# A change to a kernel

A Trainium2 kernel in Tile for eight cores. Each change is traced through the code before it is run; then its result is given, and at the end why.

## The inputs

From the reference program:

~~~python
kernel_name = 'mk_perceiver_d1_seqx_r4_888383'
~~~

The reference program's inputs, by name, type and shape, before any split over the cores:

~~~text
x: bfloat16 [8, 64, 512]
ctx_1024: bfloat16 [8, 1601, 256]
L0_xattn_Wq: bfloat16 [512, 2048]
L0_xattn_Wk: bfloat16 [256, 2048]
L0_xattn_Wv: bfloat16 [256, 2048]
L0_xattn_Wo: bfloat16 [2048, 512]
L0_xattn_gq: bfloat16 [128]
L0_xattn_gk: bfloat16 [128]
L0_attn_w_attn: bfloat16 [512, 1536]
L0_attn_b_attn: bfloat16 [1536]
L0_attn_w_proj: bfloat16 [512, 512]
L0_attn_b_proj: bfloat16 [512]
L0_ffn_w_gate_up: bfloat16 [4096, 512]
L0_ffn_w_proj: bfloat16 [512, 2048]
~~~

## The kernel

This version passes the check below.

~~~python
import concourse.bass as bass
import concourse.tile as tile
from concourse import mybir
from concourse.masks import make_identity
F32 = mybir.dt.float32
BF = mybir.dt.bfloat16
AF = mybir.ActivationFunctionType
ALU = mybir.AluOpType
AX = mybir.AxisListType
ALL = ("core_a", "core_b", "hbm")
NT = 13
NTOK = 1601
NG = 4
RLAST = NTOK - 12 * 128
def input_shard_spec():
    return {
        "x": (ALL, None, None),
        "ctx_1024": (ALL, None, None),
        "L0_ffn_w_gate_up": (ALL, None),
        "L0_ffn_w_proj": (None, ALL),
    }
def rows(t):
    return 128 if t < NT - 1 else RLAST
def kernel(tc, ins, outs):
    nc = tc.nc
    V, S, P, T, SY = nc.vector, nc.scalar, nc.gpsimd, nc.tensor, nc.sync
    out = outs[0]
    x, ctx = ins["x"], ins["ctx_1024"]
    S.preload_act_table_set("natural_log_exp_and_others")
    with tc.sbuf_pool(name="w", bufs=1) as w, tc.sbuf_pool(name="rot", bufs=2) as rot:
        early_cm = tc.sbuf_pool(name="early", bufs=1)
        early = early_cm.__enter__()
        ct = w.tile([128, NT, 256], BF, name="ct")
        wk = w.tile([128, 2, 2048], BF, name="wk")
        wq = early.tile([128, 4, 2048], BF, name="wq")
        wv = w.tile([128, 2, 2048], BF, name="wv")
        wo = w.tile([128, 16, 512], BF, name="wo")
        wa = w.tile([128, 4, 1536], BF, name="wa")
        wpa = w.tile([128, 4, 512], BF, name="wpa")
        wraw = early.tile([128, 3072], BF, name="wraw")
        xin = w.tile([128, 256], BF, name="xin")
        prow = w.tile([10, 128], BF, name="prow")
        bvB = w.tile([128, 256], BF, name="bvB")
        bpB = w.tile([128, 256], BF, name="bpB")
        wk_src = ins["L0_xattn_Wk"][:, :].rearrange("(k p) n -> p k n", p=128)
        wq_src = ins["L0_xattn_Wq"][:, :].rearrange("(k p) n -> p k n", p=128)
        def ld_wk(g):
            SY.dma_start(out=wk[:, :, g * 512:g * 512 + 512], in_=wk_src[:, :, g * 512:g * 512 + 512])
        def ld_wq(g):
            SY.dma_start(out=wq[:, :, g * 512:g * 512 + 512], in_=wq_src[:, :, g * 512:g * 512 + 512])
        def ld_ct(a, b):
            SY.dma_start(out=ct[:, a:b, :], in_=ctx[0, a * 128:b * 128, :].rearrange("(t p) c -> p t c", p=128))
        ld_ct(0, 4)
        ld_wk(0)
        for hf in range(2):
            S.dma_start(out=xin[hf * 64:hf * 64 + 64, :], in_=x[0, :, hf * 256:hf * 256 + 256])
        S.dma_start(out=prow[0:8, :], in_=ins["L0_attn_b_attn"][0:1024].rearrange("(r f) -> r f", f=128))
        S.dma_start(out=prow[8:9, :], in_=ins["L0_xattn_gq"][:].unsqueeze(0))
        S.dma_start(out=prow[9:10, :], in_=ins["L0_xattn_gk"][:].unsqueeze(0))
        ld_ct(4, 8)
        ld_ct(8, 12)
        SY.dma_start(out=ct[0:RLAST, 12, :], in_=ctx[0, 1536:1601, :])
        ld_wq(0)
        ld_wk(1)
        SY.dma_start(out=wraw[:, 0:2048].rearrange("p (r n) -> p r n", r=4), in_=ins["L0_ffn_w_gate_up"][:, :].rearrange("(r p) n -> p r n", p=128))
        SY.dma_start(out=wraw[:, 2048:3072].rearrange("p (r n) -> p r n", r=4), in_=ins["L0_ffn_w_proj"][:, :].rearrange("(r p) n -> p r n", p=128))
        ld_wq(1)
        ld_wk(2)
        ld_wq(2)
        ld_wk(3)
        ld_wq(3)
        SY.dma_start(out=wv[:], in_=ins["L0_xattn_Wv"][:, :].rearrange("(k p) n -> p k n", p=128))
        SY.dma_start(out=wo[:], in_=ins["L0_xattn_Wo"][:, :].rearrange("(k p) n -> p k n", p=128))
        SY.dma_start(out=wa[:], in_=ins["L0_attn_w_attn"][:, :].rearrange("(k p) n -> p k n", p=128))
        SY.dma_start(out=wpa[:], in_=ins["L0_attn_w_proj"][:, :].rearrange("(k p) n -> p k n", p=128))
        for hf in range(2):
            SY.dma_start(out=bvB[hf * 64:hf * 64 + 64, :], in_=ins["L0_attn_b_attn"][1024 + hf * 256:1280 + hf * 256].unsqueeze(0).broadcast_to([64, 256]))
            SY.dma_start(out=bpB[hf * 64:hf * 64 + 64, :], in_=ins["L0_attn_b_proj"][hf * 256:hf * 256 + 256].unsqueeze(0).broadcast_to([64, 256]))
        ident = w.tile([128, 128], BF, name="ident")
        identf = w.tile([128, 128], F32, name="identf")
        ones = w.tile([128, 128], BF, name="ones")
        pair = w.tile([128, 128], F32, name="pair")
        mask = w.tile([128, 64], F32, name="mask")
        eps5 = w.tile([128, 1], F32, name="eps5")
        epsf = w.tile([128, 1], F32, name="epsf")
        V.memset(ones[:], 1.0)
        V.memset(eps5[:], 1e-5)
        V.memset(epsf[:], 1.1920929e-07)
        make_identity(nc, identf[:])
        P.tensor_copy(ident[:], identf[:])
        V.tensor_scalar(pair[:, 0:64], identf[:, 0:64], 0.5, None, ALU.mult)
        V.scalar_tensor_tensor(pair[:, 0:64], identf[:, 64:128], 0.5, pair[:, 0:64], ALU.mult, ALU.add)
        V.tensor_copy(pair[:, 64:128], pair[:, 0:64])
        P.memset(mask[:], 0.0)
        for hf in range(2):
            P.affine_select(out=mask[hf * 64:hf * 64 + 64, :], in_=mask[hf * 64:hf * 64 + 64, :], compare_op=ALU.is_ge, fill=-1e30, base=0, pattern=[[-1, 64]], channel_multiplier=1)
        ctT = w.tile([128, 2, NT * 128], BF, name="ctT")
        pcol = w.tile([128, 10], F32, name="pcol")
        gvec = w.tile([128, 1], F32, name="gvec")
        X = w.tile([128, 256], F32, name="X")
        qT = w.tile([128, 16, 64], BF, name="qT")
        OT = w.tile([128, 16, 64], BF, name="OT")
        SH = w.tile([128, 3072], BF, name="SH")
        def layernorm_T(pool, src, tag):
            st = w.tile([128, 6], F32, name="st" + tag)
            mv = w.tile([128, 2], F32, name="mv" + tag)
            tot = w.tile([128, 3], F32, name="tot" + tag)
            xn = w.tile([128, 256], BF, name="xn" + tag)
            xT = w.tile([128, 2, 128], BF, name="xT" + tag)
            V.bn_stats(st[:], src)
            V.bn_aggr(mv[:], st[:])
            V.scalar_tensor_tensor(mv[:, 1:2], mv[:, 0:1], mv[:, 0:1], mv[:, 1:2], ALU.mult, ALU.add)
            ps = pool.tile([128, 2], F32, name="lnps" + tag, tag="K")
            T.matmul(ps[:], pair[:], mv[:], start=True, stop=True)
            V.tensor_copy(tot[:, 0:2], ps[:])
            V.tensor_tensor(tot[:, 2:3], tot[:, 0:1], tot[:, 0:1], ALU.mult)
            V.tensor_tensor(tot[:, 2:3], tot[:, 1:2], tot[:, 2:3], ALU.subtract)
            S.activation(tot[:, 2:3], tot[:, 2:3], AF.Ln, bias=eps5[:])
            S.activation(tot[:, 2:3], tot[:, 2:3], AF.Exp, scale=-0.5)
            V.tensor_scalar(xn[:], src, tot[:, 0:1], tot[:, 2:3], ALU.subtract, ALU.mult)
            pt = pool.tile([128, 2, 128], BF, name="lnpt" + tag, tag="K")
            for j in range(2):
                T.transpose(pt[:, j, :], xn[:, j * 128:j * 128 + 128], ident[:])
            V.tensor_copy(xT[:], pt[:])
            return xT
        with tc.psum_pool(name="pA", bufs=1) as pA, tc.manual_schedule(engines={mybir.EngineType.PE, mybir.EngineType.Activation, mybir.EngineType.DVE}):
            class KP:
                @staticmethod
                def tile(shape, dt, name, tag="K"):
                    return pA.tile(shape, dt, name=name, tag=tag, bufs=3)
            ss = pA.tile([128, NG, NT, 4], F32, name="ss")
            px = pA.tile([128, 256], F32, name="px")
            V.memset(ss[:], 1.0)
            V.tensor_copy(X[:], xin[:])
            def ctx_T(b):
                n = 4 if b < 3 else 1
                pt = KP.tile([128, 2, 512], BF, name="ctp")
                for t in range(n):
                    tt = b * 4 + t
                    for c in range(2):
                        T.transpose(pt[:, c, t * 128:t * 128 + rows(tt)], ct[0:rows(tt), tt, c * 128:c * 128 + 128], ident[0:rows(tt), 0:rows(tt)])
                ncol = 512 if b < 3 else RLAST
                V.tensor_copy(ctT[:, :, b * 512:b * 512 + ncol], pt[:, :, 0:ncol])
            NS = NG * 3
            kTs, kSs, kTt, kSt, prs, rks = {}, {}, {}, {}, {}, {}
            Ut, acc = {}, {}
            def gc(s):
                return s // 3, s % 3
            def k_unit(s, hh):
                g, c = gc(s)
                h = g * 4 + hh
                if hh == 0:
                    kTs[s] = rot.tile([128, 4, 512], BF, name="kT", bufs=3)
                    kSs[s] = rot.tile([128, 4, 512], BF, name="kS", bufs=2)
                ps = KP.tile([128, 512], F32, name="kps")
                for kt in range(2):
                    T.matmul(ps[:], wk[:, kt, h * 128:h * 128 + 128], ctT[:, kt, c * 512:c * 512 + 512], start=kt == 0, stop=kt == 1)
                S.activation(kSs[s][:, hh, :], ps[:], AF.Square)
                V.tensor_copy(kTs[s][:, hh, :], ps[:])
            def k_tail(g):
                kTt[g] = rot.tile([128, 4, RLAST], BF, name="kTt", bufs=2)
                kSt[g] = rot.tile([128, 4, RLAST], BF, name="kSt", bufs=2)
                ps = KP.tile([128, 4, RLAST], F32, name="kps4")
                for hh in range(4):
                    h = g * 4 + hh
                    for kt in range(2):
                        T.matmul(ps[:, hh, :], wk[:, kt, h * 128:h * 128 + 128], ctT[:, kt, 1536:NTOK], start=kt == 0, stop=kt == 1)
                S.activation(kSt[g][:], ps[:], AF.Square)
                V.tensor_copy(kTt[g][:], ps[:])
            def tiles(s):
                g, c = gc(s)
                return list(range(c * 4, c * 4 + (5 if c == 2 else 4)))
            def kslice(main, tail, s, t, hh):
                g, c = gc(s)
                if t == 12:
                    return tail[g][:, hh, :]
                return main[s][:, hh, (t % 4) * 128:(t % 4) * 128 + 128]
            def sumsq(s):
                g, c = gc(s)
                for t in tiles(s):
                    for hh in range(4):
                        T.matmul(ss[0:rows(t), g, t, hh:hh + 1], kslice(kSs, kSt, s, t, hh), ones[:, 0:1], start=True, stop=True)
            def rk_act(s):
                g, c = gc(s)
                n = len(tiles(s))
                rks[s] = rot.tile([128, 5, 4], F32, name="rk", bufs=3)
                S.activation(rks[s][:, 0:n], ss[:, g, c * 4:c * 4 + n], AF.Ln, bias=eps5[:], scale=1.0 / 128)
                S.activation(rks[s][:, 0:n], rks[s][:, 0:n], AF.Exp, scale=-0.5)
            sps = {}
            def score(s, j):
                g, c = gc(s)
                ts = [12] if j == 2 else [c * 4 + j * 2, c * 4 + j * 2 + 1]
                n, r = len(ts), rows(ts[0])
                if j == 0:
                    prs[s] = rot.tile([128, 5, 256], BF, name="pr", bufs=4)
                sc = pA.tile([128, 2, 4, 64], F32, name="sc", tag="sc", bufs=2)
                for u, t in enumerate(ts):
                    for hh in range(4):
                        T.matmul(sc[0:r, u, hh, :], kslice(kTs, kTt, s, t, hh), qT[:, g * 4 + hh, :], start=True, stop=True)
                sp = rot.tile([128, 2, 4, 64], F32, name="sp", bufs=3)
                V.tensor_tensor(sp[0:r, 0:n].rearrange("p u h q -> p (u h) q"), sc[0:r, 0:n].rearrange("p u h q -> p (u h) q"),
                                rks[s][0:r, j * 2:j * 2 + n, :].rearrange("p u h -> p (u h)").unsqueeze(2).broadcast_to([r, n * 4, 64]), ALU.mult)
                sps[s, j] = (sp, n, r)
            def expo(s, j):
                sp, n, r = sps[s, j]
                S.activation(prs[s][0:r, j * 2:j * 2 + n, :], sp[0:r, 0:n].rearrange("p u h q -> p u (h q)"), AF.Exp)
            def dens(s):
                g, c = gc(s)
                pr = prs[s]
                if c == 0:
                    acc[g] = rot.tile([128, 2, 256], F32, name="acc", bufs=2)
                    P.tensor_tensor(acc[g][:], pr[:, 0:2, :], pr[:, 2:4, :], ALU.add)
                else:
                    P.tensor_tensor(acc[g][:], acc[g][:], pr[:, 0:2, :], ALU.add)
                    P.tensor_tensor(acc[g][:], acc[g][:], pr[:, 2:4, :], ALU.add)
                if c == 2:
                    P.tensor_tensor(acc[g][0:RLAST, 0, :], acc[g][0:RLAST, 0, :], pr[0:RLAST, 4, :], ALU.add)
            def umm(s, j0, j1):
                g, c = gc(s)
                if c == 0 and j0 == 0:
                    Ut[g] = pA.tile([128, 2, 256], F32, name="U", tag="U", bufs=1)
                for j in range(j0, min(j1, len(tiles(s)))):
                    t = tiles(s)[j]
                    r = rows(t)
                    for c2 in range(2):
                        T.matmul(Ut[g][:, c2, :], ct[0:r, t, c2 * 128:c2 * 128 + 128], prs[s][0:r, j, :], start=t == 0 and c2 == 0, stop=t == NT - 1, skip_group_check=True)
            Usd, rbd = {}, {}
            def fin_a(g):
                Us = Usd[g] = rot.tile([128, 2, 256], BF, name="Us")
                V.tensor_copy(Us[:], Ut[g][:])
                ab = rot.tile([128, 256], BF, name="ab")
                P.tensor_tensor(ab[:], acc[g][:, 0, :], acc[g][:, 1, :], ALU.add)
                rb = KP.tile([128, 256], F32, name="rb")
                T.matmul(rb[:], ones[:], ab[:], start=True, stop=True)
                rbs = rbd[g] = rot.tile([128, 256], F32, name="rbs")
                S.activation(rbs[:], rb[:], AF.Ln)
                S.activation(rbs[:], rbs[:], AF.Exp, scale=-1.0)
            def fin_b(g):
                po = KP.tile([128, 4, 64], F32, name="po")
                for hh in range(4):
                    h = g * 4 + hh
                    for c in range(2):
                        T.matmul(po[:, hh, :], wv[:, c, h * 128:h * 128 + 128], Usd[g][:, c, hh * 64:hh * 64 + 64], start=c == 0, stop=c == 1)
                V.tensor_tensor(OT[:, g * 4:g * 4 + 4, :].rearrange("p h q -> p (h q)"), po[:].rearrange("p h q -> p (h q)"), rbd[g][:], ALU.mult)
            def fin_c(g):
                for hh in range(4):
                    h = g * 4 + hh
                    for hf in range(2):
                        T.matmul(px[hf * 64:hf * 64 + 64, :], OT[:, h, :], wo[:, h, hf * 256:hf * 256 + 256], start=h == 0, stop=h == 15)
            qd = {}
            def q_a(g):
                pq = KP.tile([128, 256], F32, name="pq")
                for hh in range(4):
                    h = g * 4 + hh
                    for kt in range(4):
                        T.matmul(pq[:, hh * 64:hh * 64 + 64], wq[:, kt, h * 128:h * 128 + 128], xT1[:, kt % 2, (kt // 2) * 64:(kt // 2) * 64 + 64], start=kt == 0, stop=kt == 3)
                qs = rot.tile([128, 256], BF, name="qs")
                qr = rot.tile([128, 256], F32, name="qr")
                S.activation(qs[:], pq[:], AF.Square)
                V.tensor_scalar(qr[:], pq[:], gvec[:], None, ALU.mult)
                qd[g] = (qs, qr)
            def q_b(g):
                qs, qr = qd[g]
                p2 = KP.tile([128, 256], F32, name="p2")
                T.matmul(p2[:], ones[:], qs[:], start=True, stop=True)
                lq = rot.tile([128, 256], F32, name="lq")
                S.activation(lq[:], p2[:], AF.Ln, bias=eps5[:], scale=1.0 / 128)
                S.activation(lq[:], lq[:], AF.Exp, scale=-0.5)
                V.tensor_tensor(qT[:, g * 4:g * 4 + 4, :].rearrange("p h q -> p (h q)"), qr[:], lq[:], ALU.mult)
            wr3 = wraw[:].rearrange("p (g e) -> p g e", e=64)
            sm = w.tile([128, 48], F32, name="sm")
            scb = w.tile([128, 48], BF, name="scb")
            rsc = w.tile([128, 48], F32, name="rsc")
            tq = early.tile([128, 3072], BF, name="tq")
            t2q = early.tile([128, 3072], BF, name="t2q")
            tq3 = tq[:].rearrange("p (g e) -> p g e", e=64)
            def quant_a(i):
                gs = slice(i * 12, i * 12 + 12)
                V.tensor_reduce(sm[:, gs], wr3[:, gs, :], AX.X, ALU.add, apply_absolute_value=True)
                if i == 3:
                    V.tensor_scalar(scb[:], sm[:], 1.0 / 64, 1e-8, ALU.mult, ALU.max)
                    V.reciprocal(rsc[:], scb[:])
                    for k in range(4):
                        ks = slice(k * 12, k * 12 + 12)
                        P.tensor_tensor(tq3[:, ks, :], wr3[:, ks, :], rsc[:, ks].unsqueeze(2).broadcast_to([128, 12, 64]), ALU.mult)
            def quant_b(i):
                cs = slice(i * 768, i * 768 + 768)
                ks = slice(i * 12, i * 12 + 12)
                V.tensor_scalar(t2q[:, cs], tq[:, cs], -0.5, -1.0, ALU.is_lt, ALU.mult)
                V.tensor_scalar(tq[:, cs], tq[:, cs], 0.5, None, ALU.is_gt)
                V.tensor_tensor(tq[:, cs], tq[:, cs], t2q[:, cs], ALU.add)
                P.tensor_tensor(tq3[:, ks, :], tq3[:, ks, :], scb[:, ks].unsqueeze(2).broadcast_to([128, 12, 64]), ALU.mult)
            def quant_T(b):
                pt = KP.tile([128, 8, 128], BF, name="wtp")
                for i in range(8):
                    if b < 2:
                        kt, rt = b * 2 + i // 4, i % 4
                        src = tq[:, rt * 512 + kt * 128:rt * 512 + kt * 128 + 128]
                    else:
                        ht, dt = i // 4, i % 4
                        src = tq[:, 2048 + dt * 256 + ht * 128:2048 + dt * 256 + ht * 128 + 128]
                    T.transpose(pt[:, i, :], src, ident[:])
                V.tensor_copy(SH[:, b * 1024:b * 1024 + 1024], pt[:].rearrange("p i q -> p (i q)"))
            extra = {}
            def at(s, slot, fn, *a):
                extra.setdefault((s, slot), []).append((fn, a))
            def run(s, slot):
                for fn, a in extra.get((s, slot), ()):
                    fn(*a)
            xT1 = None
            for s in range(NS + 2):
                g, c = gc(s)
                if s < NS and s < 3:
                    if s == 0:
                        ctx_T(0)
                    ctx_next = s + 1
                if s < NS:
                    k_unit(s, 0)
                    if s == 0:
                        pp = KP.tile([128, 10], BF, name="pp")
                        T.transpose(pp[:], prow[:], ident[0:10, 0:10])
                        V.tensor_copy(pcol[:], pp[:])
                        V.scalar_tensor_tensor(gvec[:], pcol[:, 8:9], 128.0 ** -0.5, pcol[:, 9:10], ALU.mult, ALU.mult)
                if 0 <= s - 1 < NS:
                    sumsq(s - 1)
                if s < NS:
                    k_unit(s, 1)
                run(s, 1)
                if 0 <= s - 1 < NS:
                    rk_act(s - 1)
                    score(s - 1, 0)
                if 0 <= s - 2 < NS:
                    umm(s - 2, 0, 2)
                if s < NS:
                    k_unit(s, 2)
                    if s == 0:
                        xT1 = layernorm_T(KP, X[:], "1")
                run(s, 2)
                if 0 <= s - 1 < NS:
                    expo(s - 1, 0)
                    score(s - 1, 1)
                if 0 <= s - 2 < NS:
                    umm(s - 2, 2, 5)
                if s < NS:
                    k_unit(s, 3)
                    if s < 3:
                        ctx_T(s + 1)
                    if c == 2:
                        k_tail(g)
                if 0 <= s - 1 < NS:
                    expo(s - 1, 1)
                    if (s - 1) % 3 == 2:
                        score(s - 1, 2)
                        expo(s - 1, 2)
                    dens(s - 1)
                if s == 0:
                    q_a(0)
                    q_b(0)
                if s < NS and c == 1 and g + 1 < NG:
                    q_a(g + 1)
                if s < NS and c == 2 and g + 1 < NG:
                    q_b(g + 1)
                if s - 2 >= 0 and (s - 2) % 3 == 2:
                    gg = (s - 2) // 3
                    fin_a(gg)
                    if gg < NG - 1:
                        at(s + 1, 1, fin_b, gg)
                        at(s + 1, 2, fin_c, gg)
                    else:
                        fin_b(gg)
                        fin_c(gg)
                if s in (1, 2):
                    quant_a(2 * (s - 1))
                    quant_a(2 * (s - 1) + 1)
                if s in (4, 5):
                    quant_b(2 * (s - 4))
                    quant_b(2 * (s - 4) + 1)
                if s == 7:
                    for b in range(3):
                        quant_T(b)
                    early_cm.__exit__(None, None, None)
                    late_cm = tc.sbuf_pool(name="late", bufs=1, reuse_waits="tile")
                    late = late_cm.__enter__()
                    G = late.tile([128, 8, 3072], BF, name="G")
                    M = late.tile([128, 8, 256], BF, name="M")
                    with tc.collective(replica_groups=[list(range(8))], shared_outs=[G[:]], sems=1) as cc:
                        (rv,) = cc.sems
                        cc.remote_dma_broadcast_einops(G[:], SH[:], remote_sem=rv, repeat="R p f -> S p R f")
                        cc.wait_inc(rv, 16, acquire=[G[:]])
            x1 = w.tile([128, 256], F32, name="x1")
            V.tensor_tensor(x1[:], X[:], px[:], ALU.add)
        with tc.psum_pool(name="pB", bufs=1) as pB:
            class KB:
                @staticmethod
                def tile(shape, dt, name, tag="K"):
                    return pB.tile(shape, dt, name=name, tag=tag, bufs=4)
            xT2 = layernorm_T(KB, x1[:], "2")
            x1b = w.tile([128, 256], F32, name="x1b")
            V.tensor_tensor(x1b[:], x1[:], bpB[:], ALU.add)
            def xs(xT, kt):
                return xT[:, kt % 2, (kt // 2) * 64:(kt // 2) * 64 + 64]
            pqk = KB.tile([128, 8, 64], F32, name="pqk")
            for c in range(8):
                for kt in range(4):
                    T.matmul(pqk[:, c, :], wa[:, kt, c * 128:c * 128 + 128], xs(xT2, kt), start=kt == 0, stop=kt == 3)
            qk = w.tile([128, 8, 64], BF, name="qk")
            V.tensor_tensor(qk[:], pqk[:], pcol[:, 0:8].unsqueeze(2).broadcast_to([128, 8, 64]), ALU.add)
            pv = KB.tile([128, 256], F32, name="pv")
            for kt in range(4):
                for hf in range(2):
                    T.matmul(pv[hf * 64:hf * 64 + 64, :], xs(xT2, kt), wa[:, kt, 1024 + hf * 256:1280 + hf * 256], start=kt == 0, stop=kt == 3)
            vs = w.tile([128, 256], BF, name="vs")
            V.tensor_tensor(vs[:], pv[:], bvB[:], ALU.add)
            pS = [pB.tile([128, 2, 64], F32, name="pS%d" % i) for i in range(4)]
            for c in range(4):
                for i in range(4):
                    par, cc2 = c % 2, c // 2
                    T.matmul(pS[i][par * 64:par * 64 + 64, cc2, :], qk[32 * i:32 * i + 32, c, :], qk[32 * i:32 * i + 32, 4 + c, :], start=True, stop=True)
            sm2 = w.tile([128, 4, 2, 64], F32, name="sm2")
            mx = w.tile([128, 8], F32, name="mx")
            for i in range(4):
                V.tensor_tensor(sm2[:, i], pS[i][:], mask[:].unsqueeze(1).broadcast_to([128, 2, 64]), ALU.add)
            s3 = sm2[:].rearrange("p i c k -> p (i c) k")
            V.tensor_reduce(mx[:], s3, AX.X, ALU.max)
            V.tensor_tensor(s3, s3, mx[:].unsqueeze(2).broadcast_to([128, 8, 64]), ALU.subtract)
            S.activation(s3, s3, AF.Exp, scale=32.0 ** -0.5)
            V.tensor_reduce(mx[:], s3, AX.X, ALU.add)
            V.reciprocal(mx[:], mx[:])
            pn = w.tile([128, 4, 128], BF, name="pn")
            V.tensor_tensor(pn[:].rearrange("p i (c k) -> p (i c) k", c=2), s3, mx[:].unsqueeze(2).broadcast_to([128, 8, 64]), ALU.mult)
            pT = KB.tile([128, 4, 128], BF, name="pT")
            for i in range(4):
                T.transpose(pT[:, i, :], pn[:, i, :], ident[:])
            PT = w.tile([128, 4, 128], BF, name="PT")
            V.tensor_copy(PT[:], pT[:])
            AT = w.tile([128, 2, 2, 64], BF, name="AT")
            pO = [KB.tile([128, 2, 64], F32, name="pO%d" % i) for i in range(2)]
            for par in range(2):
                for cc2 in range(2):
                    for i in range(4):
                        h = 4 * (2 * cc2 + par) + i
                        T.matmul(pO[cc2][32 * i:32 * i + 32, par, :], vs[cc2 * 64:cc2 * 64 + 64, (h % 8) * 32:(h % 8) * 32 + 32], PT[cc2 * 64:cc2 * 64 + 64, i, par * 64:par * 64 + 64], start=True, stop=True)
            for cc2 in range(2):
                V.tensor_copy(AT[:, cc2], pO[cc2][:])
            py = KB.tile([128, 256], F32, name="py")
            for c in range(4):
                for hf in range(2):
                    T.matmul(py[hf * 64:hf * 64 + 64, :], AT[:, c // 2, c % 2, :], wpa[:, c, hf * 256:hf * 256 + 256], start=c == 0, stop=c == 3)
            x2 = w.tile([128, 256], F32, name="x2")
            V.tensor_tensor(x2[:], x1b[:], py[:], ALU.add)
            xT3 = layernorm_T(KB, x2[:], "3")
        with tc.psum_pool(name="pC", bufs=1) as pC:
            py2 = pC.tile([128, 256], F32, name="py2")
            pz = pC.tile([128, 1], F32, name="pz")
            hb = w.tile([128, 16, 64], BF, name="hb")
            hq = w.tile([128, 16, 64], BF, name="hq")
            for b in range(2):
                pg = pC.tile([128, 8, 64], F32, name="pg", tag="pg", bufs=2)
                pu = pC.tile([128, 8, 64], F32, name="pu", tag="pu", bufs=2)
                for dst, base in ((pg, 0), (pu, 4)):
                    for cc2 in range(8):
                        c = b * 8 + cc2
                        slot, off = base + c // 4, (c % 4) * 128
                        for kt in range(4):
                            T.matmul(dst[:, cc2, :], G[:, slot, kt * 512 + off:kt * 512 + off + 128], xs(xT3, kt), start=kt == 0, stop=kt == 3)
                e = rot.tile([128, 8, 64], F32, name="e", tag="tmpf")
                S.activation(e[:], pg[:], AF.Silu)
                V.tensor_tensor(hb[:, b * 8:b * 8 + 8, :], e[:], pu[:], ALU.mult)
                S.activation(hq[:, b * 8:b * 8 + 8, :], hb[:, b * 8:b * 8 + 8, :], AF.Square)
            for c in range(16):
                for hf in range(2):
                    T.matmul(py2[hf * 64:hf * 64 + 64, :], hb[:, c, :], G[:, c // 2, 2048 + (c % 2) * 512 + hf * 256:2048 + (c % 2) * 512 + hf * 256 + 256], start=c == 0, stop=c == 15)
            for c in range(16):
                for hf in range(2):
                    T.matmul(pz[hf * 64:hf * 64 + 64, :], hq[:, c, :], ones[:, 0:1], start=c == 0, stop=c == 15)
            iv = w.tile([128, 1], F32, name="iv")
            S.activation(iv[:], pz[:], AF.Ln, bias=epsf[:], scale=1.0 / 2048)
            S.activation(iv[:], iv[:], AF.Exp, scale=-0.5)
            fin = w.tile([128, 256], BF, name="fin")
            V.scalar_tensor_tensor(fin[:], py2[:], iv[:], x2[:], ALU.mult, ALU.add)
            with tc.collective(replica_groups=[list(range(8))], shared_outs=[M[:]], sems=1) as cc:
                (rv,) = cc.sems
                cc.remote_dma_broadcast_einops(M[:], fin[:], remote_sem=rv, repeat="R p f -> S p R f")
                cc.wait_inc(rv, 16, acquire=[M[:]])
            SY.dma_start(out=out[:, :, 0:256].rearrange("r q f -> q r f"), in_=M[0:64])
            S.dma_start(out=out[:, :, 256:512].rearrange("r q f -> q r f"), in_=M[64:128])
        late_cm.__exit__(None, None, None)
~~~

## The check

Each version is built for the chip and then run in the instruction-level simulator with its race detector on. The run must end, and the outputs must be finite and agree with the reference within bounds. A version can fail by a data race, a semaphore race, a deadlock, NaN or inf, wrong values, a read of memory that it has not written, or a refusal by the build. The simulator fills memory that was never written with NaN and refuses most reads of bytes that still belong to an earlier tile. Tile gives a tile its slot at its first write; tiles of one tag take their slots in the order in which the code first writes them, while other ready work may be reordered; a deadlock over slots is found when the kernel is built.

## Change 1, to the kernel above

~~~diff
--- before.py
+++ after.py
@@ -50,10 +50,10 @@
             SY.dma_start(out=wq[:, :, g * 512:g * 512 + 512], in_=wq_src[:, :, g * 512:g * 512 + 512])
         def ld_ct(a, b):
             SY.dma_start(out=ct[:, a:b, :], in_=ctx[0, a * 128:b * 128, :].rearrange("(t p) c -> p t c", p=128))
+        for hf in range(2):
+            S.dma_start(out=xin[hf * 64:hf * 64 + 64, :], in_=x[0, :, hf * 256:hf * 256 + 256])
         ld_ct(0, 4)
         ld_wk(0)
-        for hf in range(2):
-            S.dma_start(out=xin[hf * 64:hf * 64 + 64, :], in_=x[0, :, hf * 256:hf * 256 + 256])
         S.dma_start(out=prow[0:8, :], in_=ins["L0_attn_b_attn"][0:1024].rearrange("(r f) -> r f", f=128))
         S.dma_start(out=prow[8:9, :], in_=ins["L0_xattn_gq"][:].unsqueeze(0))
         S.dma_start(out=prow[9:10, :], in_=ins["L0_xattn_gk"][:].unsqueeze(0))
@@ -97,41 +97,49 @@
         ctT = w.tile([128, 2, NT * 128], BF, name="ctT")
         pcol = w.tile([128, 10], F32, name="pcol")
         gvec = w.tile([128, 1], F32, name="gvec")
-        X = w.tile([128, 256], F32, name="X")
+        X = xin
         qT = w.tile([128, 16, 64], BF, name="qT")
         OT = w.tile([128, 16, 64], BF, name="OT")
         SH = w.tile([128, 3072], BF, name="SH")
-        def layernorm_T(pool, src, tag):
+        def ln_stats(pool, src, tag):
             st = w.tile([128, 6], F32, name="st" + tag)
             mv = w.tile([128, 2], F32, name="mv" + tag)
-            tot = w.tile([128, 3], F32, name="tot" + tag)
-            xn = w.tile([128, 256], BF, name="xn" + tag)
-            xT = w.tile([128, 2, 128], BF, name="xT" + tag)
+            rs = w.tile([128, 2], F32, name="rs" + tag)
             V.bn_stats(st[:], src)
             V.bn_aggr(mv[:], st[:])
             V.scalar_tensor_tensor(mv[:, 1:2], mv[:, 0:1], mv[:, 0:1], mv[:, 1:2], ALU.mult, ALU.add)
-            ps = pool.tile([128, 2], F32, name="lnps" + tag, tag="K")
+            ps = pool.tile([128, 2], F32, name="lnps" + tag)
             T.matmul(ps[:], pair[:], mv[:], start=True, stop=True)
-            V.tensor_copy(tot[:, 0:2], ps[:])
-            V.tensor_tensor(tot[:, 2:3], tot[:, 0:1], tot[:, 0:1], ALU.mult)
-            V.tensor_tensor(tot[:, 2:3], tot[:, 1:2], tot[:, 2:3], ALU.subtract)
-            S.activation(tot[:, 2:3], tot[:, 2:3], AF.Ln, bias=eps5[:])
-            S.activation(tot[:, 2:3], tot[:, 2:3], AF.Exp, scale=-0.5)
-            V.tensor_scalar(xn[:], src, tot[:, 0:1], tot[:, 2:3], ALU.subtract, ALU.mult)
-            pt = pool.tile([128, 2, 128], BF, name="lnpt" + tag, tag="K")
+            V.scalar_tensor_tensor(rs[:, 0:1], ps[:, 0:1], ps[:, 0:1], eps5[:], ALU.mult, ALU.subtract, reverse1=True)
+            S.activation(rs[:, 1:2], ps[:, 1:2], AF.Ln, bias=rs[:, 0:1])
+            S.activation(rs[:, 1:2], rs[:, 1:2], AF.Exp, scale=-0.5)
+            return ps[:, 0:1], rs[:, 1:2]
+        def ln_apply(pool, src, mean, rstd, tag):
+            xn = w.tile([128, 256], BF, name="xn" + tag)
+            xT = w.tile([128, 2, 128], BF, name="xT" + tag)
+            V.tensor_scalar(xn[:], src, mean, rstd, ALU.subtract, ALU.mult)
+            pt = pool.tile([128, 2, 128], BF, name="lnpt" + tag)
             for j in range(2):
                 T.transpose(pt[:, j, :], xn[:, j * 128:j * 128 + 128], ident[:])
             V.tensor_copy(xT[:], pt[:])
             return xT
+        def layernorm_T(pool, src, tag):
+            mean, rstd = ln_stats(pool, src, tag)
+            return ln_apply(pool, src, mean, rstd, tag)
         with tc.psum_pool(name="pA", bufs=1) as pA, tc.manual_schedule(engines={mybir.EngineType.PE, mybir.EngineType.Activation, mybir.EngineType.DVE}):
             class KP:
                 @staticmethod
                 def tile(shape, dt, name, tag="K"):
                     return pA.tile(shape, dt, name=name, tag=tag, bufs=3)
             ss = pA.tile([128, NG, NT, 4], F32, name="ss")
-            px = pA.tile([128, 256], F32, name="px")
             V.memset(ss[:], 1.0)
-            V.tensor_copy(X[:], xin[:])
+            class MP:
+                @staticmethod
+                def tile(shape, dt, name, tag="M"):
+                    return pA.tile(shape, dt, name=name, tag="M", bufs=1)
+            wup = KP.tile([128, 128], F32, name="wup")
+            for _ in range(14):
+                T.matmul(wup[:], ones[:], ones[:], start=True, stop=True)
             def ctx_T(b):
                 n = 4 if b < 3 else 1
                 pt = KP.tile([128, 2, 512], BF, name="ctp")
@@ -151,12 +159,16 @@
                 h = g * 4 + hh
                 if hh == 0:
                     kTs[s] = rot.tile([128, 4, 512], BF, name="kT", bufs=3)
-                    kSs[s] = rot.tile([128, 4, 512], BF, name="kS", bufs=2)
+                    kSs[s] = rot.tile([128, 4, 512], BF, name="kS", bufs=3)
                 ps = KP.tile([128, 512], F32, name="kps")
                 for kt in range(2):
                     T.matmul(ps[:], wk[:, kt, h * 128:h * 128 + 128], ctT[:, kt, c * 512:c * 512 + 512], start=kt == 0, stop=kt == 1)
-                S.activation(kSs[s][:, hh, :], ps[:], AF.Square)
-                V.tensor_copy(kTs[s][:, hh, :], ps[:])
+                if hh == 1:
+                    S.copy(kTs[s][:, hh, :], ps[:])
+                    P.tensor_tensor(kSs[s][:, hh, :], kTs[s][:, hh, :], kTs[s][:, hh, :], ALU.mult)
+                else:
+                    S.activation(kSs[s][:, hh, :], ps[:], AF.Square)
+                    V.tensor_copy(kTs[s][:, hh, :], ps[:])
             def k_tail(g):
                 kTt[g] = rot.tile([128, 4, RLAST], BF, name="kTt", bufs=2)
                 kSt[g] = rot.tile([128, 4, RLAST], BF, name="kSt", bufs=2)
@@ -224,32 +236,38 @@
                     r = rows(t)
                     for c2 in range(2):
                         T.matmul(Ut[g][:, c2, :], ct[0:r, t, c2 * 128:c2 * 128 + 128], prs[s][0:r, j, :], start=t == 0 and c2 == 0, stop=t == NT - 1, skip_group_check=True)
-            Usd, rbd = {}, {}
-            def fin_a(g):
+            Usd, rbd, abd = {}, {}, {}
+            def fold(g):
+                ab = abd[g] = rot.tile([128, 256], BF, name="ab")
+                P.tensor_tensor(ab[:], acc[g][:, 0, :], acc[g][:, 1, :], ALU.add)
+            def fin_u(g):
                 Us = Usd[g] = rot.tile([128, 2, 256], BF, name="Us")
                 V.tensor_copy(Us[:], Ut[g][:])
-                ab = rot.tile([128, 256], BF, name="ab")
-                P.tensor_tensor(ab[:], acc[g][:, 0, :], acc[g][:, 1, :], ALU.add)
-                rb = KP.tile([128, 256], F32, name="rb")
-                T.matmul(rb[:], ones[:], ab[:], start=True, stop=True)
+            def fin_den(g, extra_s=None):
+                rb = MP.tile([128, 256], F32, name="rb")
+                T.matmul(rb[:], ones[:], abd[g][:], start=True, stop=extra_s is None)
+                if extra_s is not None:
+                    n = len(tiles(extra_s))
+                    for j, t in enumerate(tiles(extra_s)):
+                        T.matmul(rb[:], ones[0:rows(t), :], prs[extra_s][0:rows(t), j, :], start=False, stop=j == n - 1)
                 rbs = rbd[g] = rot.tile([128, 256], F32, name="rbs")
                 S.activation(rbs[:], rb[:], AF.Ln)
                 S.activation(rbs[:], rbs[:], AF.Exp, scale=-1.0)
-            def fin_b(g):
-                po = KP.tile([128, 4, 64], F32, name="po")
+            def fin_o(g, pool=MP):
+                po = pool.tile([128, 4, 64], F32, name="po")
                 for hh in range(4):
                     h = g * 4 + hh
                     for c in range(2):
                         T.matmul(po[:, hh, :], wv[:, c, h * 128:h * 128 + 128], Usd[g][:, c, hh * 64:hh * 64 + 64], start=c == 0, stop=c == 1)
                 V.tensor_tensor(OT[:, g * 4:g * 4 + 4, :].rearrange("p h q -> p (h q)"), po[:].rearrange("p h q -> p (h q)"), rbd[g][:], ALU.mult)
-            def fin_c(g):
+            def fin_x(g):
                 for hh in range(4):
                     h = g * 4 + hh
                     for hf in range(2):
                         T.matmul(px[hf * 64:hf * 64 + 64, :], OT[:, h, :], wo[:, h, hf * 256:hf * 256 + 256], start=h == 0, stop=h == 15)
             qd = {}
             def q_a(g):
-                pq = KP.tile([128, 256], F32, name="pq")
+                pq = MP.tile([128, 256], F32, name="pq")
                 for hh in range(4):
                     h = g * 4 + hh
                     for kt in range(4):
@@ -261,7 +279,7 @@
                 qd[g] = (qs, qr)
             def q_b(g):
                 qs, qr = qd[g]
-                p2 = KP.tile([128, 256], F32, name="p2")
+                p2 = MP.tile([128, 256], F32, name="p2")
                 T.matmul(p2[:], ones[:], qs[:], start=True, stop=True)
                 lq = rot.tile([128, 256], F32, name="lq")
                 S.activation(lq[:], p2[:], AF.Ln, bias=eps5[:], scale=1.0 / 128)
@@ -291,7 +309,7 @@
                 V.tensor_tensor(tq[:, cs], tq[:, cs], t2q[:, cs], ALU.add)
                 P.tensor_tensor(tq3[:, ks, :], tq3[:, ks, :], scb[:, ks].unsqueeze(2).broadcast_to([128, 12, 64]), ALU.mult)
             def quant_T(b):
-                pt = KP.tile([128, 8, 128], BF, name="wtp")
+                pt = MP.tile([128, 8, 128], BF, name="wtp")
                 for i in range(8):
                     if b < 2:
                         kt, rt = b * 2 + i // 4, i % 4
@@ -301,81 +319,82 @@
                         src = tq[:, 2048 + dt * 256 + ht * 128:2048 + dt * 256 + ht * 128 + 128]
                     T.transpose(pt[:, i, :], src, ident[:])
                 V.tensor_copy(SH[:, b * 1024:b * 1024 + 1024], pt[:].rearrange("p i q -> p (i q)"))
-            extra = {}
-            def at(s, slot, fn, *a):
-                extra.setdefault((s, slot), []).append((fn, a))
-            def run(s, slot):
-                for fn, a in extra.get((s, slot), ()):
-                    fn(*a)
-            xT1 = None
+            ctx_T(0)
+            mean1, rstd1 = ln_stats(MP, X[:], "1")
+            px = None
             for s in range(NS + 2):
                 g, c = gc(s)
-                if s < NS and s < 3:
-                    if s == 0:
-                        ctx_T(0)
-                    ctx_next = s + 1
-                if s < NS:
+                live, sl, su = s < NS, 0 <= s - 1 < NS, 0 <= s - 2 < NS
+                if live:
                     k_unit(s, 0)
-                    if s == 0:
-                        pp = KP.tile([128, 10], BF, name="pp")
-                        T.transpose(pp[:], prow[:], ident[0:10, 0:10])
-                        V.tensor_copy(pcol[:], pp[:])
-                        V.scalar_tensor_tensor(gvec[:], pcol[:, 8:9], 128.0 ** -0.5, pcol[:, 9:10], ALU.mult, ALU.mult)
-                if 0 <= s - 1 < NS:
+                if sl:
                     sumsq(s - 1)
-                if s < NS:
+                if s == 0:
+                    xT1 = ln_apply(MP, X[:], mean1, rstd1, "1")
+                if live and c == 1 and g + 1 < NG:
+                    q_a(g + 1)
+                gf = (s - 5) // 3
+                if live and c == 2 and gf >= 0:
+                    fin_den(gf)
+                if live:
                     k_unit(s, 1)
-                run(s, 1)
-                if 0 <= s - 1 < NS:
+                if sl:
                     rk_act(s - 1)
                     score(s - 1, 0)
-                if 0 <= s - 2 < NS:
+                if su:
                     umm(s - 2, 0, 2)
-                if s < NS:
+                if live:
                     k_unit(s, 2)
-                    if s == 0:
-                        xT1 = layernorm_T(KP, X[:], "1")
-                run(s, 2)
-                if 0 <= s - 1 < NS:
+                if s == 0:
+                    pp = MP.tile([128, 10], BF, name="pp")
+                    T.transpose(pp[:], prow[:], ident[0:10, 0:10])
+                    V.tensor_copy(pcol[:], pp[:])
+                    V.scalar_tensor_tensor(gvec[:], pcol[:, 8:9], 128.0 ** -0.5, pcol[:, 9:10], ALU.mult, ALU.mult)
+                    ctx_T(1)
+                    q_a(0)
+                if live and c == 1 and g + 1 < NG:
+                    q_b(g + 1)
+                if live and c == 2 and gf >= 0:
+                    fin_o(gf)
+                if sl:
                     expo(s - 1, 0)
                     score(s - 1, 1)
-                if 0 <= s - 2 < NS:
+                if su:
                     umm(s - 2, 2, 5)
-                if s < NS:
+                if s in (1, 2):
+                    ctx_T(s + 1)
+                if live:
                     k_unit(s, 3)
-                    if s < 3:
-                        ctx_T(s + 1)
                     if c == 2:
                         k_tail(g)
-                if 0 <= s - 1 < NS:
+                if s == 0:
+                    q_b(0)
+                if sl:
                     expo(s - 1, 1)
                     if (s - 1) % 3 == 2:
                         score(s - 1, 2)
                         expo(s - 1, 2)
-                    dens(s - 1)
-                if s == 0:
-                    q_a(0)
-                    q_b(0)
-                if s < NS and c == 1 and g + 1 < NG:
-                    q_a(g + 1)
-                if s < NS and c == 2 and g + 1 < NG:
-                    q_b(g + 1)
-                if s - 2 >= 0 and (s - 2) % 3 == 2:
-                    gg = (s - 2) // 3
-                    fin_a(gg)
-                    if gg < NG - 1:
-                        at(s + 1, 1, fin_b, gg)
-                        at(s + 1, 2, fin_c, gg)
-                    else:
-                        fin_b(gg)
-                        fin_c(gg)
+                    if s - 1 < NS - 1:
+                        dens(s - 1)
+                        if (s - 1) % 3 == 2 or s - 1 == NS - 2:
+                            fold((s - 1) // 3)
+                if su and (s - 2) % 3 == 2:
+                    fin_u((s - 2) // 3)
+                if s == NS:
+                    px = KP.tile([128, 256], F32, name="px")
+                    for gg in range(NG - 1):
+                        fin_x(gg)
+                    fin_den(NG - 1, NS - 1)
+                if s == NS + 1:
+                    fin_o(NG - 1)
+                    fin_x(NG - 1)
                 if s in (1, 2):
                     quant_a(2 * (s - 1))
                     quant_a(2 * (s - 1) + 1)
                 if s in (4, 5):
                     quant_b(2 * (s - 4))
                     quant_b(2 * (s - 4) + 1)
-                if s == 7:
+                if s == 6:
                     for b in range(3):
                         quant_T(b)
                     early_cm.__exit__(None, None, None)
~~~

### Trace

1. Hunks in order.
- The `xin` loads move ahead of `ld_ct(0, 4)`.
- `X = xin` replaces the F32 copy.
- LayerNorm is split into `ln_stats` and `ln_apply`. The mean stays in PSUM, and `rs` replaces `tot`.
- `px` leaves its own bank, a tag `M` (bufs=1) appears, and 14 `wup` matmuls are added.
- `kS` goes from 2 to 3 slots. Head 1 uses `S.copy` and a GpSimd square.
- `fin_a/b/c` become `fold`, `fin_u`, `fin_den`, `fin_o`, `fin_x`.
- `pq`, `p2` and `wtp` move to tag `M`.
- The main loop is reordered, and the `quant_T` block with `early_cm.__exit__` moves from `s == 7` to `s == 6`.

2. PSUM banks in `pA`. `ss` is 4·13·4·4 = 832 B, one bank. K has 3, M 1, `sc` 2 (2048 B each), `U` 1: total 8. `px` takes a K slot at s=12, when no `k_unit` is left to want one. It fits exactly.

3. Does `X = xin` lose anything? The old X was a copy of the bf16 `xin`, so the values are equal. The residual add takes bf16 X from SBUF and `px` from PSUM, one PSUM tensor input. `xin` is written by both loads before `bn_stats`. Closed.

4. New LayerNorm arithmetic. `rs[:, 0:1]` is mean·mean, then `subtract` with `reverse1=True`, giving eps5 − mean². `Ln(ps[:, 1:2] + rs0)` is ln(E[x²] − mean² + eps), and `Exp` with scale −0.5 gives rstd. Are there two PSUM inputs in that Vector instruction? One is a tensor and one a pointer scalar; the Trainium skill's PSUM page says that pointer scalars do not count toward the one-input limit. `ln_apply` takes a PSUM mean and an SBUF rstd, both F32. Closed.

5. Can tag M with one slot lock up at s=0? `lnps1` is held until `xn` is made in `ln_apply`. No other M tile is written between them, since `ctx_T` and `k_unit` use K. `lnpt1` follows, then `pp`, `pq`, `p2`, each copied out by Vector or Scalar before the next is written. `gvec` is written before `q_a(0)` reads it. At s=5, `rb` is read by Ln before `po` writes. At s=4, `pq` then `p2`. At s=6, three `wtp` (2048 B each), each evacuated. No reversed order appears.

6. Head 1. `S.copy` fills `kTs` from PSUM, then `P.tensor_tensor` squares it from SBUF to SBUF, so GpSimd touches no PSUM. `sumsq(s-1)` reads `kSs` through the tile's tracked dependency. Rounding K to bf16 before squaring is a small error. Closed.

7. The denominator. `dens` runs for steps 0 to 10. `fold` runs at steps 2, 5, 8 and 10, so `fold(3)` holds chunks 0 and 1 of group 3. `fin_den(3, 11)` adds tiles 8 to 12: four with 128 rows and the last with 1601 − 1536 = 65, all after `expo(11, 2)`. Every tile is counted once. `gf` is −1 at s=2, then 0, 1, 2 at s=5, 8, 11, after `fin_u` at s=4, 7, 10. `U` is evacuated at s=4 before `umm(3, 0, 2)` writes again at s=5. `fin_x(0..2)` at s=12 follow `fin_o(2)` at s=11. The `px` halves sit in different quadrants. Closed.

8. SBUF, since a 4 KiB slot was added. `w` adds up to about 94176 B with 32 B padding, `rot` to 61856 B, and `late` is 49152 + 4096 = 53248 B. The sum is 209280 B against about 208 KiB. It fits with about 3500 B left.

9. The moved exit. Which tiles lie in `early`? `wq = early.tile([128, 4, 2048], BF, name="wq")`, `wraw`, `tq` and `t2q`. `quant_b(2)` and `quant_b(3)` run at s=5, so `tq` is complete before `quant_T` at s=6. That part holds.

10. Who still reads `wq`? `q_a(g)` multiplies by `wq[:, kt, h * 128:h * 128 + 128]`. It is called under `live and c == 1 and g + 1 < NG`:
- s=1: g=0, reads for group 1.
- s=4: g=1, reads for group 2.
- s=7: g=2, reads for group 3, columns 1536 to 2047.

The last call comes one trip after `if s == 6: ... early_cm.__exit__(None, None, None)`. In the old code the exit stood at the end of s=7, after `q_a(3)` in the same trip. So `wq` is read after its pool has been closed.

11. Are those bytes really taken? `early` held 16384 + 3·6144 = 34816 B. `late` opens at once with `G` at 49152 B. From step 8, only about 212800 − 94176 − 61856, about 56800 B, remain for it, so an untouched region of 49152 B beside the 34816 B cannot exist. At most about 22000 B lie outside `early`, and `G` must cover at least about 27000 of its 34816 B. The part not covered is at most about 7800 B, less than the 16384 B of `wq`, so `wq` is overlapped. Its last-read columns lie at the end of each of four 4096 B rows, spread through the tile, so some of them are covered.

12. What orders the write against the read? `cc.remote_dma_broadcast_einops(G[:], SH[:], ...)` is traced at s=6. A wait on the closed pool's tiles covers the reads made before the exit, the last being `q_a(2)` at s=4. The `wait_inc(rv, 16, acquire=[G[:]])` orders readers of `G`, and `q_a(3)` reads `wq`, not `G`. The Tensor engine's read at s=7 therefore has no printed wait against writes arriving from eight cores. The Trainium skill warns that unsynchronised access to the same memory is a real hazard, as the engines are independent. If the write lands first, queries of heads 12 to 15 use FFN bytes.

13. Weighing. The arithmetic, M slots, banks and space close. The fault is the use of `wq` after `early` is closed, present on every run: an unordered read against the remote write of `G`. The builder might instead reject the late access, but the printed lines do not settle that. The forecast is a data race on the `wq` and `G` bytes.

Verdict before the run: it fails with a data race (chance of passing: 9 in 100).

### Result

The version passed the check.

## Why change 1 passed

A near version read memory that it had not written, or went out of bounds:

~~~text
concourse.bass_interp.WorkerFailure: Worker process crashed during simulation: 1 (exit code 1), 2 (exit code 1), 3 (exit code 1), 4 (exit code 1), 5 (exit code 1), 6 (exit code 1), 7 (exit code 1), 8 (exit code 1)
Worker 1 raised RuntimeError: Attempt to read data for sbuf tensor ctT_168 (id: 25) accessed memory that's uninitialized
(The other workers' errors are in this exception's `raised`, and on stderr.)
~~~

From that version to this one:

~~~diff
--- before.py
+++ after.py
@@ -362,4 +362,6 @@
                 if su:
                     umm(s - 2, 2, 5)
+                if s in (1, 2):
+                    ctx_T(s + 1)
                 if live:
                     k_unit(s, 3)
@@ -368,6 +370,4 @@
                 if s == 0:
                     q_b(0)
-                if s in (1, 2):
-                    ctx_T(s + 1)
                 if sl:
                     expo(s - 1, 1)
~~~

The tightest place is the order of `ctx_T` and `k_tail`. `k_tail(0)` runs at s=2 and multiplies by `ctT[:, kt, 1536:NTOK]`; only `ctx_T(3)` writes those 65 columns. Here `if s in (1, 2): ctx_T(s + 1)` stands before `k_unit(s, 3)` and `k_tail(g)`, so at s=2 the copy into `ctT` is traced first and the matmul waits for it. The earlier kernel kept the same order inside `k_unit(s, 3)`'s block. The near version called `ctx_T(s + 1)` after `q_b(0)`, behind `k_tail(g)`: nothing earlier wrote the tail columns, which matches "accessed memory that's uninitialized" on `ctT`. The other blocks are in time: `ctx_T(1)` at s=0, `ctx_T(2)` at s=1. The deciding rule, from the code and the message: a read depends only on writes traced before it.

The early close of `early` also holds. `q_a(3)` reads `wq` at s=7, after the exit at s=6. The likely protection is that a tile's release depends on all its accessors and is generated from the whole traced program, so with `reuse_waits="tile"` the reuse by `G` waits for `q_a(3)` too. With `repeat=` every sender pushes into every core's `G`, so this wait has to hold the peers' sends as well. No cycle shows: `cc.wait_inc` as written here executes nothing and holds no engine, and the Pool work that Tensor needs before `q_a(3)` is traced ahead of the broadcast.

On a chip. No chip run of this version is shown, and a pass in the simulator leaves that open.

The trace in hindsight. Step 12 failed: "A wait on the closed pool's tiles covers the reads made before the exit, the last being `q_a(2)` at s=4." It assumed without checking that closing the pool freezes the list of readers. Tile schedules when its context exits, and a release depends on all accessors, so the traced read at s=7 can count. The pass agrees with that, although no printed run isolates it. The byte overlap in step 11 recounts correctly (94176 + 61856 + 53248 = 209280); it only shows that an ordering is needed, not that one is missing. Step 13's "present on every run" falls with it.

No step checked the order of the moved `ctx_T` calls (step 5 only notes that they use tag K), although the diff takes `ctx_T(s + 1)` out of one place and adds `ctx_T(1)` and `ctx_T(s + 1)` at two others. Setting `ctT[:, kt, 1536:NTOK]` in `k_tail` beside `ctx_T(3)` at s=2 would have shown both the risk and the line that closes it.

To carry over. When a loop is reordered, pair each moved producer with its earliest reader in the same trip, tail blocks included. Before calling a read after a pool's exit unordered, check whether the release counts all traced accessors or only those before the exit.
